# A change to a kernel

A Trainium2 kernel in raw Bass. Each change is traced through the code before it is run; then its result is given, and at the end why.

## The inputs

From the reference program:

~~~python
kernel_name = 'mk_seq_preln_d1_jaxref_r8_daf3a8'
~~~

The reference program's inputs, by name, type and shape:

~~~text
L0_attn_x: float32 [1, 2048, 256]
L0_attn_global_tokens: float32 [1, 16, 256]
L0_attn_ln_scale: float32 [256]
L0_attn_ln_bias: float32 [256]
L0_attn_Wq: float32 [256, 256]
L0_attn_Wk: float32 [256, 256]
L0_attn_Wv: float32 [256, 256]
L0_attn_Wo: float32 [256, 256]
L0_ffn_gate_w: float32 [64, 256]
L0_ffn_w_gate: float32 [64, 176, 256]
L0_ffn_w_up: float32 [64, 176, 256]
L0_ffn_w_down: float32 [64, 256, 176]
L0_ffn_sh_gate: float32 [352, 256]
L0_ffn_sh_up: float32 [352, 256]
L0_ffn_sh_down: float32 [256, 352]
~~~

## The kernel

This version passes the check below. Parts that the changes do not touch are left out, as marked.

~~~python
from contextlib import ExitStack
from itertools import groupby
import concourse.bass as bass
from concourse import mybir
F32 = mybir.dt.float32
BF16 = mybir.dt.bfloat16
I32 = mybir.dt.int32
U32 = mybir.dt.uint32
ALU = mybir.AluOpType
ACT = mybir.ActivationFunctionType
AX = mybir.AxisListType
P = 128
T, D = 2048, 256
NT = T // P
DC = D // P
H, HD, G, WIN = 16, 16, 16, 32
BLK = 64
NB = P // BLK
WK = WIN + BLK
NK = WK + G
RG = 4
NJ = H // RG
HV = HD + 1
EX, TOPK, F, FS = 64, 6, 176, 352
CAP = 2 * ((T * TOPK + EX - 1) // EX)
MAIN = 256
TPE = CAP // P
FT = F - P
W1C = 2 * P + 64 + FT
META = D
ROW = 272
ZW = 2176
ZN = EX * P * ROW // (P * ZW)
LN_EPS = 1e-5
SM_SCALE = float(HD) ** -0.5
# ... lines 36 to 41 stand in the diff
NPAIR = (NT - NL - NTL) // 2
NTP = NTL // 2
NQ = NT // 4
WARM = (10, 3, 2)
PIECES = ((0, 1), (1, 3), (4, 4), (8, 4), (12, 4))
NORMED = (0, 1, NQ, 2 * NQ)
BY_DVE = range(2, 6)
FSP = FC * P
AHEAD = 12
FIXED = UN
LEVELS = ((1, 128), (2, 124), (2, 120), (1, 116), (1, 112), (8, 108), (8, 104), (7, 100), (8, 96), (7, 92),
          (2, 88), (7, 84), (3, 80), (2, 76), (1, 72))
BY_RANK = [P] * FIXED + [h for n, h in LEVELS for _ in range(n)]
RUNS = ((0, 20), (44, EX), (20, 44))
RANKS = [r for first, end in RUNS for r in range(first, end)]
HALF = [BY_RANK[r] for r in RANKS]
KEY = 1 << 18
WSLOT = 2 * W1C + 2 * D
class Step:
    def __init__(self, off, i=None, coef=0):
        self.off, self.i, self.coef = off, i, coef
    def __add__(self, n):
        return Step(self.off + n, self.i, self.coef)
    def __sub__(self, n):
        return self + -n
    def times(self, per, n=0):
        const = per * self.off + n
        return const if self.i is None else self.i * (per * self.coef) + const
    def turn(self, per, n=0, ring=UN):
        const = per * (self.off // ring) + n
        return const if self.i is None else self.i * (per * self.coef // ring) + const
    @property
    def slot(self):
        return self.off % UN
    @property
    def odd(self):
        return self.off % 2
    def first(self, n=1):
        return self.i is None and self.off < n
def build(nc, x, glob, ln_s, ln_b, wq, wk, wv, wo, gate, w1, w2, shg, shu, shd, out):
    rows = nc.dram_tensor("expert_rows", (EX * CAP, ROW), F32, kind="Internal").ap()
    acc_b = nc.dram_tensor("acc_b", (T, D), F32, kind="Internal").ap()
    with ExitStack() as ctx:
        def sb(name, shape, dt=F32):
            return ctx.enter_context(nc.sbuf_tensor(name, shape, dt))
        def sem(name):
            return ctx.enter_context(nc.semaphore(name))
        def sem2(name, n=2):
            return [sem(f"{name}{j}") for j in range(n)]
        PS = ctx.enter_context(nc.psum_tensor("PS", [P, 8, 512], F32))
        passed = sem("passed")
        def hold(e, sm, value):
            e.wait_ge(sm, value)
            if not isinstance(value, int):
                e.sem_inc(passed, 1)
# ... lines 97 to 105 left out
        wq_s, wk_s, wv_s, wo_s = (sb(n, [P, DC, D]) for n in ("wq_s", "wk_s", "wv_s", "wo_s"))
# ... lines 107 to 109 left out
        shd_s = sb("shd_s", [P, 3, D])
        XN = sb("XN", [P, 2, D])
# ... lines 112 to 131 left out
        SMX = sb("SMX", [P, NT * D])
        SM = SMX[:, 0:2 * H * NK].rearrange("p (t h k) -> p t h k", t=2, h=H)
        XA = SMX[:, 0:NTL * D].rearrange("p (t d) -> p t d", t=NTL)
# ... lines 135 to 137 left out
        AO = sb("AO", [P, 2, D])
        AOT = sb("AOT", [P, 2, DC, P])
        X1 = sb("X1", [P, NT, D])
        XR = sb("XR", [P, UN, ROW])
# ... lines 142 to 145 left out
        etop = sb("etop", [P, TOPK])
# ... lines 147 to 151 left out
        hot = sb("hot", [P, 2, TOPK, EX], BF16)
        half = sb("half", [P, TOPK // 2, EX], BF16)
        hotp = sb("hotp", [P, TOPK, EX])
        M = sb("M", [P, 2, EX], BF16)
        Macc = sb("Macc", [P, EX], BF16)
        place = sb("place", [P, TOPK])
        over = sb("over", [P, TOPK])
        slotf = sb("slotf", [P, TOPK])
        slot = sb("slot", [P, UN, TOPK], I32)
        expert_col = sb("expert_col", [EX, P])
        tie = sb("tie", [EX, EX])
        room = sb("room", [1, EX])
        rank_at = sb("rank_at", [EX, EX])
        count_e = sb("count_e", [EX, 1])
        diag = sb("diag", [EX, EX])
        key_row = sb("key_row", [EX, EX])
        key_col = sb("key_col", [EX, 1])
        above = sb("above", [EX, EX])
        rank = sb("rank", [EX, 1])
        at_rank = sb("at_rank", [EX, EX])
        by_rank = sb("by_rank", [P, EX])
        ids = sb("ids", [1, EX], I32)
        excess = sb("excess", [1, EX])
        most = sb("most", [1, 1])
        spill = sb("spill", [1, 1])
        crowded = sb("crowded", [1, 1], I32)
        TH = sb("TH", [P, FC, P])
        SG1 = sb("SG1", [P, FC, P])
        SH = sb("SH", [P, FC, P])
        TH2 = sb("TH2", [P, FC, 2 * P])
        SG2 = sb("SG2", [P, FC, 2 * P])
        SH2 = sb("SH2", [P, FC, 2 * P])
        W1 = sb("W1", [P, UN, DC, W1C])
        W2 = sb("W2", [P, UN, 2, D])
# ... lines 186 to 197 stand in the diff
        VW_flat = VW[:, :, :, :, :].rearrange("p u n h v -> p (u n h v)")
        lent = [(XB_flat, k) for k in range(3)] + [(zero[:, :], 0)] + [(SMX[:, :], k) for k in range(3)] + [(VW_flat, 0)]
        def w1_home(j):
            if j < UN:
                return W1[:, j]
            flat, k = lent[j - UN]
            return flat[:, k * WSLOT:k * WSLOT + 2 * W1C].rearrange("p (c n) -> p c n", c=DC)
        def w2_home(j):
            if j < UN:
                return W2[:, j]
            flat, k = lent[j - UN]
            return flat[:, k * WSLOT + 2 * W1C:(k + 1) * WSLOT].rearrange("p (t d) -> p t d", t=2)
        W1S = [w1_home(j) for j in range(AHEAD)]
        W2S = [w2_home(j) for j in range(AHEAD)]
        gkv_loaded, wq_loaded = sem("gkv_loaded"), sem("wq_loaded")
        ln_loaded, wog_loaded = sem("ln_loaded"), sem("wog_loaded")
        ident_ready, mask_ready = sem("ident_ready"), sem("mask_ready")
        sh_loaded = sem("sh_loaded")
        init_done = sem("init_done")
        dconst = sem("dconst")
        zero_ready, tile_zeroed = sem("zero_ready"), sem2("tile_zeroed", TPE)
        glob_done, glob_evac, glob_values = sem("glob_done"), sem("glob_evac"), sem("glob_values")
        x_loaded = sem2("x_loaded", len(PIECES))
        dve_l = sem("dve_l")
# ... lines 222 to 228 left out
        vw_loaded = sem2("vw_loaded", UN)
# ... lines 230 to 232 left out
        ao_ready, x2_ready = sem("ao_ready"), sem("x2_ready")
        var_ready, rstd_ready = sem("var_ready"), sem("rstd_ready")
        x2t_done, x2t_evac = sem("x2t_done"), sem("x2t_evac")
        gate_done, pos_done = sem("gate_done"), sem("pos_done")
        gmax_ready, gexp_ready, topi_ready = sem("gmax_ready"), sem("gexp_ready"), sem("topi_ready")
        choice_ready, wts_ready = sem("choice_ready"), sem("wts_ready")
        m_ready, macc_ready = sem("m_ready"), sem("macc_ready")
        pos_read = sem("pos_read")
        token_ready = sem("token_ready")
        slot_ready, slot_stored = sem("slot_ready"), sem2("slot_stored", UN)
        cnt_done, order_const = sem("cnt_done"), sem("order_const")
        rank_ready, order_done, order_ready = sem("rank_ready"), sem("order_done"), sem("order_ready")
        routed = sem("routed")
        g_done, u_done = sem("g_done"), sem("u_done")
        tanh_ready, sg_ready = sem("tanh_ready"), sem("sg_ready")
        g2_done, u2_done, d2_done = sem("g2_done"), sem("u2_done"), sem("d2_done")
        th2_ready, sg2_ready, sh2_ready = sem("th2_ready"), sem("sg2_ready"), sem("sh2_ready")
        sh_mul, shd_done, sh_add = sem("sh_mul"), sem("shd_done"), sem("sh_add")
        b_ready, out_filled = sem("b_ready"), sem("out_filled")
        ew_loaded = sem2("ew_loaded", AHEAD)
        w2_doubled = sem("w2_doubled")
        idx_ready = sem("idx_ready")
        xg_loaded = sem2("xg_loaded", UN)
        dve_e = sem("dve_e")
        et_done, et_evac = sem("et_done"), sem("et_evac")
# ... lines 258 to 264 stand in the diff
        S_ps = PS[:, 0:4, 0:NJ * NK].rearrange("p g (j k) -> p g j k", j=NJ)
        SM_v = SM[:, :, :, :].rearrange("p t (g j) k -> p t g j k", g=RG)
        PT_ps = PS[0:NK, 0:4, :].rearrange("p g (j q) -> p g j q", j=NJ)
        AOT_ps = PS[:, 4, 0:D].rearrange("p (c q) -> p c q", c=DC)
        XT_ps = PS[:, 4, D:2 * D].rearrange("p (c q) -> p c q", c=DC)
        O_ps = PS[:, 4, 0:H * HV].rearrange("p (h v) -> p h v", h=H)
        X2T_ps = PS[:, 5, 0:D].rearrange("p (c q) -> p c q", c=DC)
        gate_ps = PS[:, 5, D:D + EX]
        pos_ps = PS[:, 5, D + EX:D + 2 * EX]
        cnt_ps = PS[:, 5, D + 2 * EX:D + 3 * EX]
        order_ps = PS[:, 5, 0:EX]
        sorted_ps = PS[0:1, 5, EX:2 * EX]
        down_ps = PS[:, 6, 0:D]
        V_ps = PS[:, 6, 0:D]
        WO_ps = PS[:, 6, D:2 * D]
        last_pos_ps = PS[:, 6, 0:EX]
        u_ps = PS[:, 6, 0:FSP].rearrange("p (f t) -> p f t", f=FC)
        Q_ps = PS[:, 7, 0:D].rearrange("p (c q) -> p c q", c=DC)
        K_ps = PS[:, 7, D:2 * D].rearrange("p (c q) -> p c q", c=DC)
        g_ps = PS[:, 7, 0:FSP].rearrange("p (f t) -> p f t", f=FC)
        LB, LP, LC, LD, LE, LF = 1, 2, 3, 4, 5, 6
        def steps(step):
            for j in range(max(LP + NT + NPAIR + 1, NT + LF)):
                step(j)
# ... lines 289 to 297 left out
        def pair_ps(first, h):
            n = (2 - h) * 2 * P
            return PS[:, first + h, 0:n].rearrange("p (f t) -> p f t", t=2 * P)
# ... lines 301 to 304 left out
        def in_flight(engine, step, even):
            if not even:
                for p in range(EX):
                    step(Step(p))
                return
            for p in range(AHEAD):
                step(Step(p))
            with engine.Fori(0, EX // AHEAD - 2) as i:
                for j in range(AHEAD):
                    step(Step(AHEAD + j, i, AHEAD))
            for p in range(AHEAD * (EX // AHEAD - 1), EX):
                step(Step(p))
        def rest_in_flight(engine, step):
            with engine.Fori(0, EX // AHEAD) as i:
                for j in range(AHEAD):
                    step(Step(EX + j, i, AHEAD))
            for p in range(EX + EX // AHEAD * AHEAD, 2 * EX):
                step(Step(p))
        def has(e, end):
            return e.i is not None or 0 <= e.off < end
        def even_half(e):
            return P
        def graded_half(e):
            return HALF[e.off]
        def moved(half):
# ... lines 330 to 337 stand in the diff
            return v[b * P:(b + n) * P, :].rearrange("(t p) d -> p t d", p=P)
        TAIL = (4, 7)
        NE = 3
        ctx.enter_context(nc.allow_low_precision(reason="whole numbers up to 16"))
        block = ctx.enter_context(nc.Block())
        def zero_piece(engine, t, k):
            dst = rows.rearrange("(e t p) r -> t e (p r)", t=TPE, p=P)[t].rearrange("e (h w) -> e h w", h=2)
            return engine.dma_start(dst[:, :, k * ZW:(k + 1) * ZW], zero[:, :])
        @block.sync
        def _(sp):
            def piece(q):
                t, n = PIECES[q]
                sp.dma_start(X1[:, t:t + n, :], x[t * P:(t + n) * P, :].rearrange("(t p) d -> p t d", p=P))\
                  .then_inc(x_loaded[q], 16)
            piece(0)
            sp.dma_start(lns[:, 0, :], ln_s).then_inc(ln_loaded, 16)
            sp.dma_start(lns[:, 1, :], ln_b).then_inc(ln_loaded, 16)
            for q in range(1, len(PIECES)):
                piece(q)
            chunk = "(c p) n -> p c n"
            for dst, src in ((wo_s, wo), (gate_s, gate)):
                sp.dma_start(dst[:, :, :], src.rearrange(chunk, p=P)).then_inc(wog_loaded, 16)
            sp.dma_start(shg_s[:, :, 0:FS], shg.rearrange(chunk, p=P)).then_inc(sh_loaded, 16)
            sp.dma_start(shu_s[:, :, 0:FS], shu.rearrange(chunk, p=P)).then_inc(sh_loaded, 16)
            sp.dma_start(shd_s[:, 0:2, :], shd[0:2 * P, :].rearrange(chunk, p=P)).then_inc(sh_loaded, 16)
            sp.dma_start(shd_s[0:FS - 2 * P, 2, :], shd[2 * P:FS, :]).then_inc(sh_loaded, 16)
            def weights(e, j):
                sp.dma_start(W1S[j], w1[bass.ds(e, 1)].rearrange("e p c n -> p (e c) n")).then_inc(ew_loaded[j], 16)
                sp.dma_start(W2S[j][:, 0, :], w2[bass.ds(e, 1), 0:P].rearrange("e p n -> p (e n)")).then_inc(ew_loaded[j], 16)
                sp.dma_start(W2S[j][0:FT, 1, :], w2[bass.ds(e, 1), P:F].rearrange("e p n -> p (e n)"))\
                  .then_inc(ew_loaded[j], 16)
            slots = rows.rearrange("(e s) r -> e s r", e=EX)
            def expert_rows(e, j, first, nt, half=P):
                h = moved(half)
                sp.dma_start(XG[0:h, j, 0:nt, :],
                             slots[bass.ds(e, 1), first:first + nt * h, :].rearrange("e (p t) r -> p (e t) r", t=nt))\
                  .then_inc(xg_loaded[j], 16)
            def expert(p):
                return sp.value_load(ids[0:1, bass.ds(p, 1)], min_val=0, max_val=EX - 1)
# ... lines 377 to 401 left out
            for j in range(FIXED, AHEAD - 2):
                weights(expert(j), j)
            full = sp.value_load(crowded[0:1, 0:1], min_val=0, max_val=T)
            with sp.If(full < 1):
                for p in range(EX - UN):
# ... lines 407 to 410 left out
                    if p < 2:
                        weights(expert(AHEAD - 2 + p), AHEAD - 2 + p)
                    if p + AHEAD < EX:
                        sp.wait_ge(dn_done, p + 1)
                        weights(expert(p + AHEAD), p % AHEAD)
            with sp.Else():
                for j in range(AHEAD - 2, AHEAD):
                    weights(expert(j), j)
                with sp.Fori(0, EX // AHEAD - 1) as i:
                    for j in range(AHEAD):
                        hold(sp, et_done, i * AHEAD + (j + 1))
                        hold(sp, idx_ready, i * AHEAD + (j + 1))
                        expert_rows(expert(i * AHEAD + (j + UN)), j % UN, 0, 2)
                        hold(sp, dn_done, i * AHEAD + (j + 1))
                        weights(expert(i * AHEAD + (j + AHEAD)), j)
                for p in range(EX - EX % AHEAD - AHEAD, EX - UN):
# ... lines 427 to 429 left out
                    if p + AHEAD < EX:
                        sp.wait_ge(dn_done, p + 1)
                        weights(expert(p + AHEAD), p % AHEAD)
                def rest(p, j):
                    hold(sp, idx_ready, p + (EX - UN + 1))
                    hold(sp, dn_done, p + (EX - UN + 1))
                    e = expert(p)
                    expert_rows(e, j % UN, MAIN, 1)
                    weights(e, j % AHEAD)
                with sp.Fori(0, EX // AHEAD) as i:
                    for j in range(AHEAD):
                        rest(i * AHEAD + j, EX + j)
                for p in range(EX - EX % AHEAD, EX):
# ... lines 443 to 453 left out
        def _(pe):
            def warm(n):
                for _ in range(n):
                    pe.matmul(PS[0:WK, 5, 0:P], ident[:, 0:WK], ident[:, :], start=True, stop=True)
            pe.wait_ge(ident_ready, 1)
            warm(WARM[0])
            def global_keys():
                pe.wait_ge(gkv_loaded, 16 * 3)
                for c in range(DC):
                    for d in range(DC):
                        mm = pe.matmul(PS[:, 0, c * G:(c + 1) * G], wk_s[:, d, c * P:(c + 1) * P], gT[:, d, :],
                                       start=(d == 0), stop=(d == DC - 1))
                mm.then_inc(glob_done, 1)
            def global_values():
                for d in range(DC):
                    mm = pe.matmul(PS[WK:NK, 5, 0:D], gT[:, d, :], wv_s[:, d, :], start=(d == 0), stop=(d == DC - 1),
# ... lines 470 to 485 left out
            def step(s):
# ... lines 487 to 514 left out
                if live(a):
# ... lines 516 to 530 left out
                    elif a < LP:
# ... lines 532 to 657 left out
            def pair_down(p):
# ... lines 659 to 664 left out
                for t in range(2):
                    for f in range(FC):
                        mm = pe.matmul(PS[:, ps, t * D:(t + 1) * D], hid[:, f, t * P:(t + 1) * P], shd_s[:, f, :],
# ... lines 668 to 769 left out
            full = pe.value_load(crowded[0:1, 0:1], min_val=0, max_val=T)
            def experts(nt, end, half):
                def rows_t(e):
                    h = half(e)
                    pe.wait_ge(xg_loaded[e.slot], e.turn(16, 16))
                    if not e.first(2):
                        pe.wait_ge(et_evac, e.times(1, -1))
                    for t in range(nt):
                        for d in range(DC):
                            mm = pe.transpose(PS[:, e.odd, d * MAIN + t * h:d * MAIN + (t + 1) * h],
                                              XG[0:h, e.slot, t, d * P:(d + 1) * P], ident[0:h, 0:h])
                    mm.then_inc(et_done, 1)
                def hidden(e):
                    j, q, n = home(e), e.odd, nt * half(e)
                    pe.wait_ge(ew_loaded[j], e.turn(48, 48, AHEAD))
# ... lines 785 to 787 left out
                    for u in range(2):
                        for d in range(DC):
                            mm = pe.matmul(PS[:, 2 + q, u * MAIN:u * MAIN + n], W1S[j][:, d, u * P:(u + 1) * P],
                                           XET[:, q, d, 0:n], start=(d == 0), stop=(d == DC - 1))
                    mm.then_inc(gu_done, 1)
                    for d in range(DC):
                        mm = pe.matmul(PS[0:W1C - 2 * P, TAIL[q], 0:n], W1S[j][:, d, 2 * P:W1C], XET[:, q, d, 0:n],
                                       start=(d == 0), stop=(d == DC - 1))
                    mm.then_inc(gt_done, 1)
                def down(e):
                    j, q, h = home(e), e.odd, half(e)
# ... lines 799 to 801 left out
                    if not e.first():
                        pe.wait_ge(y_ready, sums_before(e, nt))
                    c = slice(q * D, (q + 1) * D)
                    for t in range(nt):
                        pe.matmul(PS[0:h, 5 + t, c], HE[:, q, 0, t * h:(t + 1) * h], W2S[j][:, 0, :], start=True, stop=False)
                    for t in range(nt):
                        r = slice(64 * t, 64 * t + FT)
                        mm = pe.matmul(PS[0:h, 5 + t, c], HE[r, q, 1, t * h:(t + 1) * h], W2S[j][r, 1, :],
                                       start=False, stop=True)
                    mm.then_inc(dn_done, 1)
                def step(e):
                    if has(e + 1, end):
                        hidden(e + 1)
                    if has(e + 2, end):
# ... lines 816 to 847 left out
        def _(act):
# ... lines 849 to 863 left out
            def globals_in():
                act.wait_ge(glob_done, 1)
                gk = PS[:, 0, 0:DC * G].rearrange("p (c g) -> p c g", c=DC)
# ... lines 867 to 882 left out
            def queries_keys(a):
# ... lines 884 to 886 left out
                for e in range(2):
                    act.mul(QT[:, a % 2, :, :, e, :], Q_ps.rearrange("p c (k q) -> p c k q", k=NB), parity[:, e:e + 1])
# ... lines 889 to 895 left out
            def step(s):
                a, b1, b2, c, d1, d2, e1 = (s - k for k in (0, LB, LP, LC, LD, LE, LE))
                if s == LF + 1:
                    na = T // P * D // 4
# ... lines 900 to 952 left out
                if live(d1):
# ... lines 954 to 959 left out
                    act.activation(etop[:, :], top[:, 0:TOPK], ACT.Exp, bias=gmax[:, 0:1], accum_out=esum[:, 0:1])
# ... lines 961 to 975 left out
            def router_exps(d1):
# ... lines 977 to 979 left out
                act.activation(etop[:, :], top[:, 0:TOPK], ACT.Exp, bias=gmax[:, 0:1], accum_out=esum[:, 0:1])
# ... lines 981 to 990 left out
            pt_copies(B, 0)
            pt_copies(B, 2)
            router_exps(B - 2)
            pair_tanh(0)
            rows_out(B - 1)
            attended_out(B)
            router_exps(B - 1)
            pair_tanh(1)
            rows_out(B)
            router_exps(B)
            for p in range(2, NPAIR):
                pair_tanh(p)
            act.wait_ge(order_ready, 1)
            full = act.value_load(crowded[0:1, 0:1], min_val=0, max_val=T)
            def experts(nt, end, half):
                def silus(e):
                    q, n = e.odd, nt * half(e)
                    act.wait_ge(gu_done, e.times(1, 1))
                    if not e.first(2):
                        act.wait_ge(h_ready, e.times(2, -2))
                    act.activation(SL[:, q, 0, 0:n], PS[:, 2 + q, 0:n], ACT.Silu).then_inc(silu_ready, 1)
                    act.wait_ge(gt_done, e.times(1, 1))
                    act.activation(SL[0:FT, q, 1, 0:n], PS[0:FT, TAIL[q], 0:n], ACT.Silu).then_inc(silu_ready, 1)
                def weighted(e):
# ... lines 1015 to 1025 stand in the diff
                    act.copy(W2S[j][64:64 + FT, 1, :], W2S[j][0:FT, 1, :]).then_inc(w2_doubled, 1)
                def step(e):
                    if has(e + 1, end):
                        silus(e + 1)
                    weighted(e)
                    if nt == 2 and has(e + 2, end):
                        doubled(e + 2)
                if nt == 1:
                    silus(Step(EX))
                    rest_in_flight(act, step)
                    return
                doubled(Step(0))
                doubled(Step(1))
                silus(Step(0))
                in_flight(act, step, half is even_half)
            def closing():
                for p in range(NPAIR, NPAIR + NTP):
                    for h, fs in pair_halves():
                        act.wait_ge(g2_done, 2 * p + h + 1)
                        if p > NPAIR:
                            act.wait_ge(sh2_ready, 2 * (p - 1) + h + 1)
                        elif p > 0:
                            act.wait_ge(sg2_ready, 2 * (p - 1) + h + 1)
                        act.activation(TH2[:, fs, :], pair_ps(0, h), ACT.Silu).then_inc(th2_ready, 1)
            with act.If(full < 1):
# ... lines 1051 to 1058 left out
        def _(dve):
# ... lines 1060 to 1064 left out
            dve.tensor_reduce(parity[:, :], ident[:, :].rearrange("p (b e d) -> p e b d", e=2, d=HD), AX.XY, ALU.add)\
               .then_inc(dconst, 2)
            class Chain:
                def __init__(self, sem, s, per, base=0):
                    self.sem, self.s, self.per, self.n, self.base = sem, s, per, 0, base
                def __call__(self, ins, held=False):
# ... lines 1071 to 1073 left out
                    if held:
                        hold(dve, self.sem, value)
                    else:
                        dve.wait_ge(self.sem, value)
                def end(self):
# ... lines 1079 to 1090 left out
            def global_values():
                dve.wait_ge(glob_done, 2)
                for t in range(UN):
                    for k in range(NB):
                        i = dve.tensor_copy(VW[WK:NK, t, k, :, 0:HD], PS[WK:NK, 5, 0:D].rearrange("p (h v) -> p h v", h=H))
                i.then_inc(glob_values, 1)
            def clear():
                dve.memset(Macc[:, :], 0.0)
                dve.memset(ones[:, :], 1.0)
                dve.memset(XR[:, :, META:ROW], 0.0)
# ... lines 1101 to 1106 left out
            def link(ins):
                linked[0] += 1
                ins.then_inc(dve_l, 1)
                dve.wait_ge(dve_l, linked[0])
# ... lines 1111 to 1113 left out
            def residual(c):
# ... lines 1115 to 1118 left out
                signal(dve.scalar_tensor_tensor(out=x1, in0=x1, scalar=res_scale[:, c:c + 1], in1=WO_ps,
                                                op0=ALU.mult, op1=ALU.add), x1_ready, c + 1)
# ... lines 1121 to 1124 left out
                dve.tensor_scalar(veps[:, :], mv3[:, 1:2], LN_EPS, None, ALU.add).then_inc(var_ready, 1)
            def weights(d2):
                wts = XR[:, d2 % UN, META + TOPK:META + 2 * TOPK]
                dve.wait_ge(gexp_ready, d2 + 1)
                link(dve.scalar_tensor_tensor(out=wsum[:, :], in0=gsum[:, :], scalar=1e-20, in1=esum[:, :],
                                              op0=ALU.mult, op1=ALU.add))
                link(dve.reciprocal(winv[:, :], wsum[:, :]))
                dve.tensor_scalar(wts, etop[:, :], winv[:, 0:1], None, ALU.mult).then_inc(wts_ready, 1)
            def marks(d2, ps=pos_ps):
                dve.wait_ge(pos_done, d2 + 1)
                signal(dve.tensor_tensor(hotp[:, :, :], hot[:, d2 % 2],
                                         ps.unsqueeze(1).broadcast_to([P, TOPK, EX]), ALU.mult), pos_read, d2 + 1)
# ... lines 1137 to 1143 left out
            def slots(d2):
                link(dve.tensor_reduce(place[:, :], hotp[:, :, :], AX.X, ALU.add))
                link(dve.tensor_scalar(over[:, :], place[:, :], float(CAP - 1), float(BIG), ALU.is_gt, ALU.mult))
                link(dve.scalar_tensor_tensor(out=slotf[:, :], in0=XR[:, d2 % UN, META:META + TOPK], scalar=float(CAP),
                                              in1=place[:, :], op0=ALU.mult, op1=ALU.add))
                if d2 >= UN:
                    dve.wait_ge(slot_stored[d2 % UN], 96 * (d2 // UN))
                signal(dve.tensor_tensor(slot[:, d2 % UN, :], slotf[:, :], over[:, :], ALU.add), slot_ready, d2 + 1)
            def lists(d1):
                idx = XR[:, d1 % UN, META:META + TOPK]
                link(dve.tensor_copy(idx, topi[:, 0:TOPK]))
                if d1 >= 2:
                    dve.wait_ge(macc_ready, d1 - 1)
                n = TOPK // 2
                link(dve.tensor_tensor(hot[:, d1 % 2], iota_e[:, :].unsqueeze(1).broadcast_to([P, TOPK, EX]),
                                       idx.unsqueeze(2).broadcast_to([P, TOPK, EX]), ALU.is_equal))
                link(dve.tensor_tensor(half[:, :, :], hot[:, d1 % 2, 0:n, :], hot[:, d1 % 2, n:2 * n, :], ALU.add))
                link(dve.tensor_tensor(half[:, 0, :], half[:, 0, :], half[:, 1, :], ALU.add))
                signal(dve.tensor_tensor(M[:, d1 % 2, :], half[:, 0, :], half[:, 2, :], ALU.add), m_ready, d1 + 1)
            def rows(c):
# ... lines 1164 to 1167 left out
                dve.tensor_scalar(XR[:, c % UN, 0:D], X1[:, c, :], mv3[:, 0:1], rstd3[:, 0:1],
# ... lines 1169 to 1176 left out
            def step(s):
                b1, b2, c, d1, d2, e1, e2 = (s - k for k in (LB, LP, LC, LD, LE, LE, LF))
                if live(b1):
# ... lines 1180 to 1184 left out
                    for g in range(RG):
# ... lines 1186 to 1192 left out
                        dve.scalar_tensor_tensor(out=sm, in0=sp_, scalar=SM_SCALE,
                                                 in1=mk,
                                                 op0=ALU.mult, op1=ALU.add).then_inc(s_read, 1)
                if early(e2):
                    dve.wait_ge(shd_done, e2 + 1)
                    dve.scalar_tensor_tensor(out=X1[:, e2, :], in0=down_ps, scalar=res_shift[:, e2:e2 + 1], in1=X1[:, e2, :],
                                             op0=ALU.add, op1=ALU.add).then_inc(sh_add, 1)
                if live(b1):
                    for k in range(2):
# ... lines 1202 to 1205 left out
                        dve.tensor_reduce(smax[:, b1 % 2, h], SM[:, b1 % 2, h, :], AX.X, ALU.max, negate=True)\
                           .then_inc(max_ready, 1)
                if live(b1) and b1 + 2 in BY_DVE:
# ... lines 1209 to 1211 left out
                    dve.tensor_scalar(XN[:, n % 2, :], X1[:, n, :], scale1[:, n:n + 1], shift1[:, n:n + 1],
                                      ALU.mult, ALU.add).then_inc(xn_by_dve, 1)
# ... lines 1214 to 1221 left out
                if early(e1):
# ... lines 1223 to 1225 left out
                    dve.scalar_tensor_tensor(out=SG1[:, :, :], in0=TH[:, :, :], scalar=1.0, in1=g_ps,
                                             op0=ALU.add, op1=ALU.mult).then_inc(sg_ready, 1)
# ... lines 1228 to 1249 left out
            def pair_add(p):
                dve.wait_ge(d2_done, p + 1)
                for t in range(2):
                    b = NL + 2 * p + t
                    dve.scalar_tensor_tensor(out=X1[:, b, :], in0=PS[:, pair_home(p)[1], t * D:(t + 1) * D],
                                             scalar=res_shift[:, b:b + 1], in1=X1[:, b, :],
                                             op0=ALU.add, op1=ALU.add).then_inc(sh_add, 1)
            def pair_product(p):
                for h, fs in pair_halves():
# ... lines 1259 to 1261 left out
                    dve.scalar_tensor_tensor(out=SG2[:, fs, :], in0=TH2[:, fs, :], scalar=1.0, in1=pair_ps(0, h),
                                             op0=ALU.add, op1=ALU.mult).then_inc(sg2_ready, 1)
# ... lines 1264 to 1305 left out
            def ranks():
# ... lines 1307 to 1310 left out
                link(dve.tensor_reduce(count_e[:, :], diag[:, :], AX.X, ALU.add))
                link(dve.scalar_tensor_tensor(out=key_row[:, :], in0=cnt_ps[0:EX, :], scalar=float(EX), in1=tie[:, :],
                                              op0=ALU.mult, op1=ALU.add))
                link(dve.tensor_tensor(diag[:, :], key_row[:, :], eye, ALU.mult))
                link(dve.tensor_reduce(key_col[:, :], diag[:, :], AX.X, ALU.add))
                link(dve.tensor_scalar(above[:, :], key_row[:, :], key_col[:, 0:1], None, ALU.is_gt))
                link(dve.tensor_reduce(rank[:, :], above[:, :], AX.X, ALU.add))
                dve.tensor_scalar(at_rank[:, :], rank_at[:, :], rank[:, 0:1], None, ALU.is_equal).then_inc(rank_ready, 1)
            def order():
                dve.wait_ge(order_done, 1)
                link(dve.tensor_tensor(excess[:, :], sorted_ps, room[:, :], ALU.subtract))
                link(dve.tensor_reduce(most[:, :], excess[:, :], AX.X, ALU.max))
                link(dve.tensor_scalar(spill[:, :], most[:, :], 0.0, None, ALU.max))
                link(dve.tensor_copy(crowded[:, :], spill[:, :]))
                link(dve.tensor_copy(ids[:, :], order_ps[0:1, :]))
                dve.tensor_copy(by_rank[:, :], order_ps).then_inc(order_ready, 1)
            for p in range(3, NPAIR):
                if p == 3:
                    ranks()
                pair_product(p)
                if p == 3:
                    order()
                pair_hidden(p)
                if p < NPAIR - 1:
                    pair_add(p - 1)
            dve.wait_ge(order_ready, 1)
            full = dve.value_load(crowded[0:1, 0:1], min_val=0, max_val=T)
# ... lines 1338 to 1357 stand in the diff
                    n = nt * half(e)
                    dve.wait_ge(et_done, e.times(1, 1))
                    if not e.first(2):
                        dve.wait_ge(gt_done, e.times(1, -1))
                    dve.tensor_copy(XET[:, e.odd, :, 0:n],
                                    PS[:, e.odd, :].rearrange("p (c n) -> p c n", c=DC)[:, :, 0:n]).then_inc(et_evac, 1)
                def product(e):
                    q, n = e.odd, nt * half(e)
                    dve.wait_ge(silu_ready, e.times(2, 1))
                    if not e.first(2):
                        dve.wait_ge(dn_done, e.times(1, -1))
                    dve.tensor_tensor(HE[:, q, 0, 0:n], SL[:, q, 0, 0:n], PS[:, 2 + q, MAIN:MAIN + n], ALU.mult)\
                       .then_inc(h_ready, 1)
                def tail_products(e):
                    q, h = e.odd, half(e)
                    dve.wait_ge(silu_ready, e.times(2, 2))
                    for t in range(nt):
                        c = slice(t * h, (t + 1) * h)
                        i = dve.tensor_tensor(HE[64 * t:64 * t + FT, q, 1, c], SL[0:FT, q, 1, c],
                                              PS[64:64 + FT, TAIL[q], c], ALU.mult)
                    i.then_inc(h_ready, 1)
                def step(e):
                    if has(e + 1, end):
                        product(e + 1)
                    if has(e + 2, end):
                        rows_t(e + 2)
                    if has(e + 1, end):
# ... lines 1385 to 1405 left out
            def closing():
# ... lines 1407 to 1411 left out
                signal(dve.tensor_tensor(X1[:, NT - NTL:NT, :], XA[:, :, :], XB[:, 0:NTL, :], ALU.add), rest_summed, 1)
# ... lines 1413 to 1423 left out
        def _(pool):
            count = [0]
            def link(ins):
                count[0] += 1
                ins.then_inc(cst, 1)
                pool.wait_ge(cst, count[0])
# ... lines 1430 to 1436 left out
            def norms(first, n):
# ... lines 1438 to 1440 left out
                link(pool.tensor_scalar(vt1[:, r], var, 1.0 + LN_EPS, LN_EPS * LN_EPS, ALU.mult, ALU.add))
# ... lines 1442 to 1444 left out
            def residual_norms(first, n):
                r = slice(first, first + n)
                var, p = mv1[:, r, 1], power[:, 0:n]
                link(pool.tensor_scalar(rt2[:, r], var, LN_EPS, None, ALU.add))
                link(pool.tensor_tensor(rt1[:, r], rt2[:, r], p, ALU.pow))
                pool.tensor_tensor(res_shift[:, r], neg1[:, r], rt1[:, r], ALU.mult)
                pool.tensor_scalar(res_scale[:, r], rt1[:, r], 1.0, None, ALU.add).then_inc(res_ready, 1)
            norms(0, 1)
            pool.memset(tri[:, :], 1.0)
            link(pool.memset(mask[:, :, :], 0.0))
            for e in range(2):
                mk = mask[e * BLK:(e + 1) * BLK, :, 0:WK]
                link(pool.affine_select(out=mk, in_=mk, compare_op=ALU.is_gt, fill=NEG, base=0,
                                        pattern=[[0, NB], [1, WK]], channel_multiplier=-1))
                link(pool.affine_select(out=mk, in_=mk, compare_op=ALU.is_ge, fill=NEG, base=WIN,
                                        pattern=[[0, NB], [-1, WK]], channel_multiplier=1))
            pool.memset(mask[:, 0, 0:WIN], NEG).then_inc(mask_ready, 1)
            norms(1, NQ - 1)
            link(pool.affine_select(out=tri[:, :], in_=tri[:, :], compare_op=ALU.is_gt, fill=0.0, base=0,
                                    pattern=[[1, P]], channel_multiplier=-1))
            pool.wait_ge(zero_ready, 1)
            pool.wait_ge(wq_loaded, 16)
            pool.wait_ge(wog_loaded, 16 * 2)
            for k in range(ZN):
                zero_piece(pool, 0, k).then_inc(tile_zeroed[0], 16)
            norms(NQ, NQ)
            norms(2 * NQ, 2 * NQ)
            residual_norms(0, NQ)
            residual_norms(NQ, NT - NQ)
# ... lines 1474 to 1479 stand in the diff
                pool.tensor_scalar(tie[:, 0:FIXED], tie[:, 0:FIXED], float(KEY), None, ALU.mult)
                first = 0
                for h, run in groupby(HALF):
                    n = len(list(run))
                    pool.memset(room[:, first:first + n], 2.0 * h)
                    first += n
                first = 0
                for rank_0, end in RUNS:
                    n = end - rank_0
                    pool.iota(rank_at[:, first:first + n], pattern=[[1, n]], base=rank_0, channel_multiplier=0,
                              allow_small_or_imprecise_dtypes=True)
                    first += n
                pool.iota(tie[:, FIXED:EX], pattern=[[-1, EX - FIXED]], base=EX - 1 - FIXED, channel_multiplier=0,
                          allow_small_or_imprecise_dtypes=True).then_inc(order_const, 1)
            def step(s):
                b1, c, d1, d2 = s - LB, s - LC, s - LD, s - LE
                def root(c):
                    pool.wait_ge(var_ready, c + 1)
                    if c > 0:
                        pool.wait_ge(x2_ready, c)
                    pool.tensor_tensor(rstd3[:, :], veps[:, :], power[:, 0:1], ALU.pow).then_inc(rstd_ready, 1)
                if live(c) and c < NT - 1:
                    root(c)
                if s == LF + 3:
# ... lines 1504 to 1507 left out
                if live(d1):
                    if d1 >= UN:
                        pool.wait_ge(slot_stored[d1 % UN], 96 * (d1 // UN))
                    pool.tensor_copy(XR[:, d1 % UN, META + 2 * TOPK:META + 2 * TOPK + 1], token1[:, d1:d1 + 1])\
                        .then_inc(token_ready, 1)
                if live(d2):
# ... lines 1514 to 1517 left out
                    pool.tensor_tensor(Macc[:, :], Macc[:, :], M[:, d2 % 2, :], ALU.add).then_inc(macc_ready, 1)
# ... lines 1519 to 1521 left out
                    pool.wait_ge(wts_ready, d2 + 1)
                    pool.wait_ge(token_ready, d2 + 1)
                    if live(b1 + 1):
                        pool.wait_ge(s_done, 2 * (b1 + 2))
                    elif b1 >= NT:
                        pool.wait_ge(pv_done, RG * NT)
                    for k in range(TOPK):
                        if c == NT - 1 and k == TOPK // 2:
                            root(c)
                        pool.indirect_dma_start(rows, bass.IndirectOffsetOnAxis(ap=slot[:, d2 % UN, k:k + 1], axis=0),
                                                XR[:, d2 % UN, :], None, bounds_check=EX * CAP - 1,
                                                oob_is_err=False).then_inc(slot_stored[d2 % UN], 16)
            steps(step)
            for t in range(UN):
                pool.wait_ge(slot_stored[t], 96 * NT // UN)
            pool.sem_inc(routed, 1)
            def fill(b, n):
                pool.dma_start(tokens(out, b, n), X1[:, b:b + n, :]).then_inc(out_filled, 16)
            pool.wait_ge(x1_ready, NT)
            fill(NT - NTL, NTL)
            pool.wait_ge(sh_add, 2 * NQ)
            fill(0, 2 * NQ)
            pool.wait_ge(order_ready, 1)
            full = pool.value_load(crowded[0:1, 0:1], min_val=0, max_val=T)
# ... lines 1546 to 1559 stand in the diff
            def main_even(e):
                main(e, P)
            def main_graded(e):
                main(e, moved(HALF[e.off]))
# ... lines 1564 to 1577 stand in the diff
                pool.dma_start(piece(out), piece(acc_b), accum_op=ALU.add, max_dma_last_dim=4096).then_inc(folded, 16)
            with pool.If(full < 1):
                in_flight(pool, main_graded, False)
            with pool.Else():
                in_flight(pool, main_even, True)
                landed(2)
                rest_in_flight(pool, rest)
                landed(3)
            landed(2)
            pool.sem_inc(adds_closed, 1)
            fold()
            pool.wait_ge(folded, 16)
def kernel(**inputs):
    import numpy as _np
    import concourse.bacc as _bacc
    from concourse import mybir as _mybir
    from concourse.bass_utils import run_bass_kernel_spmd as _run
    a = {k: _np.asarray(v) for k, v in inputs.items()}
    wg = a["L0_ffn_w_gate"].transpose(0, 2, 1)
    wu = a["L0_ffn_w_up"].transpose(0, 2, 1)
    w1 = _np.zeros((EX, D, W1C), wg.dtype)
    w1[:, :, 0:P] = wg[:, :, 0:P]
    w1[:, :, P:2 * P] = wu[:, :, 0:P]
    w1[:, :, 2 * P:2 * P + FT] = wg[:, :, P:F]
    w1[:, :, 2 * P + 64:W1C] = wu[:, :, P:F]
    data = [
        ("x", a["L0_attn_x"].reshape(T, D)), ("glob", a["L0_attn_global_tokens"].reshape(G, D).T),
        ("ln_s", a["L0_attn_ln_scale"].reshape(DC, P).T), ("ln_b", a["L0_attn_ln_bias"].reshape(DC, P).T),
        ("wq", a["L0_attn_Wq"].T), ("wk", a["L0_attn_Wk"].T), ("wv", a["L0_attn_Wv"].T), ("wo", a["L0_attn_Wo"].T),
        ("gate", a["L0_ffn_gate_w"].T),
        ("w1", w1.reshape(EX, DC, P, W1C).transpose(0, 2, 1, 3)),
        ("w2", a["L0_ffn_w_down"].transpose(0, 2, 1)),
        ("shg", a["L0_ffn_sh_gate"].T), ("shu", a["L0_ffn_sh_up"].T), ("shd", a["L0_ffn_sh_down"].T),
# ... lines 1611 to 1617 left out
    args.append(nc.dram_tensor("out", (T, D), F32, kind="ExternalOutput").ap())
    build(nc, *args)
    r = _run(nc, [arrays], core_ids=[0])
    return r.results[0]["out"].reshape(1, T, D)
~~~

## The check

Each version is built for the chip and then run in the instruction-level simulator with its race detector on. The run must end, and the outputs must be finite and agree with the reference within bounds. A version can fail by a data race, a semaphore race, a deadlock, NaN or inf, wrong values, a read of memory that it has not written, or a refusal by the build. The simulator fills memory that was never written with NaN and refuses most reads of bytes that still belong to an earlier tile.

## Change 1, to the kernel above

~~~diff
--- before.py
+++ after.py
@@ -36,6 +36,7 @@
 NEG = -1e30
 BIG = 1 << 15
 UN = 4
+YS = 6
 FC = 3
 NL = 2
 NTL = 4
@@ -186,12 +187,12 @@
         XG = sb("XG", [P, UN, 2, ROW])
         XET = sb("XET", [P, 2, DC, MAIN])
         hit = sb("hit", [P, 2, TOPK])
-        wsel = sb("wsel", [P, UN, 2])
+        wsel = sb("wsel", [P, AHEAD, 2])
         lost = sb("lost", [P, 2])
-        dest = sb("dest", [P, UN, 2], I32)
+        dest = sb("dest", [P, AHEAD, 2], I32)
         SL = sb("SL", [P, 2, 2, MAIN])
         HE = sb("HE", [P, 2, 2, MAIN])
-        YE = sb("YE", [P, UN, 2, D])
+        YE = sb("YE", [P, YS, 2, D])
         zero = sb("zero", [P, ZW])
         XB = sb("XB", [P, NT, D])
         XB_flat = XB[:, :, :].rearrange("p t d -> p (t d)")
@@ -258,7 +259,7 @@
         gu_done, gt_done = sem("gu_done"), sem("gt_done")
         silu_ready, h_ready = sem("silu_ready"), sem("h_ready")
         dn_done, y_ready = sem("dn_done"), sem("y_ready")
-        y_stored = sem2("y_stored", UN)
+        y_stored = sem2("y_stored", YS)
         adds_closed, rest_loaded, rest_summed = sem("adds_closed"), sem("rest_loaded"), sem("rest_summed")
         folded, out_stored = sem("folded"), sem("out_stored")
         cst = sem("cst")
@@ -330,8 +331,12 @@
             return (half + 15) // 16 * 16
         def home(e):
             return e.off % AHEAD
+        def y_home(e):
+            return e.off % YS
+        def y_uses(j, end=EX):
+            return (end - 1 - j) // YS + 1
         def adds_before(e, nt):
-            return e.turn(32) if nt == 2 else e.turn(16, 16 * EX // UN)
+            return e.turn(32, 0, YS) if nt == 2 else e.turn(16, 16 * y_uses(y_home(e)), YS)
         def sums_before(e, nt):
             return e.times(2) if nt == 2 else e.times(1, EX)
         def tokens(v, b, n):
@@ -1015,11 +1020,11 @@
                     h = half(e)
                     act.wait_ge(dn_done, e.times(1, 1))
                     act.wait_ge(idx_ready, e.times(1, 1))
-                    if not e.first(UN):
-                        act.wait_ge(y_stored[e.slot], adds_before(e, nt))
+                    if not e.first(YS):
+                        act.wait_ge(y_stored[y_home(e)], adds_before(e, nt))
                     for t in range(nt):
-                        act.mul(YE[0:h, e.slot, t, :], PS[0:h, 5 + t, e.odd * D:(e.odd + 1) * D],
-                                wsel[0:h, e.slot, t:t + 1]).then_inc(y_ready, 1)
+                        act.mul(YE[0:h, y_home(e), t, :], PS[0:h, 5 + t, e.odd * D:(e.odd + 1) * D],
+                                wsel[0:h, home(e), t:t + 1]).then_inc(y_ready, 1)
                 def doubled(e):
                     j = home(e)
                     act.wait_ge(ew_loaded[j], e.turn(48, 48, AHEAD))
@@ -1338,20 +1343,22 @@
             def experts(nt, end, half):
                 def choices(e):
                     h = moved(half(e))
-                    j = e.slot
+                    j, k = e.slot, home(e)
                     link = Chain(dve_e, e, NE)
                     dve.wait_ge(xg_loaded[j], e.turn(16, 16))
-                    if not e.first(UN):
-                        dve.wait_ge(y_stored[j], adds_before(e, nt))
-                    idx, wts = (XG[0:h, j, 0:nt, META + k * TOPK:META + (k + 1) * TOPK] for k in range(2))
+                    if nt == 1:
+                        dve.wait_ge(y_stored[y_home(e)], adds_before(e, nt))
+                    elif not e.first(AHEAD):
+                        dve.wait_ge(y_stored[y_home(e)], e.turn(32, -32, YS))
+                    idx, wts = (XG[0:h, j, 0:nt, META + n * TOPK:META + (n + 1) * TOPK] for n in range(2))
                     token = XG[0:h, j, 0:nt, META + 2 * TOPK]
                     hh = hit[0:h, 0:nt, :]
                     which = e if nt == 2 else e - EX
                     link(dve.scalar_tensor_tensor(out=hh, in0=idx, scalar=by_rank[0:h, bass.ds(which.times(1), 1)], in1=wts,
                                                   op0=ALU.is_equal, op1=ALU.mult))
-                    link(dve.tensor_reduce(wsel[0:h, j, 0:nt], hh, AX.X, ALU.add))
+                    link(dve.tensor_reduce(wsel[0:h, k, 0:nt], hh, AX.X, ALU.add))
                     link(dve.tensor_scalar(lost[0:h, 0:nt], token, 0.0, float(BIG), ALU.is_equal, ALU.mult))
-                    dve.scalar_tensor_tensor(out=dest[0:h, j, 0:nt], in0=lost[0:h, 0:nt], scalar=-1.0, in1=token,
+                    dve.scalar_tensor_tensor(out=dest[0:h, k, 0:nt], in0=lost[0:h, 0:nt], scalar=-1.0, in1=token,
                                              op0=ALU.add, op1=ALU.add).then_inc(idx_ready, 1)
                     link.end()
                 def rows_t(e):
@@ -1474,6 +1481,7 @@
             for k in range(ZN):
                 zero_piece(pool, 1, k).then_inc(tile_zeroed[1], 16)
             def order_constants():
+                pool.memset(YE[:, UN:YS, :, :], 0.0)
                 pool.iota(expert_col[:, :], pattern=[[0, P]], base=0, channel_multiplier=1, allow_small_or_imprecise_dtypes=True)
                 link(pool.iota(tie[:, 0:FIXED], pattern=[[-1, FIXED]], base=FIXED, channel_multiplier=0,
                                allow_small_or_imprecise_dtypes=True))
@@ -1546,14 +1554,14 @@
             def added(e, target, nt, h):
                 for t in range(nt):
                     hold(pool, y_ready, sums_before(e, nt) + (t + 1))
-                    pool.indirect_dma_start(target, bass.IndirectOffsetOnAxis(ap=dest[0:h, e.slot, t:t + 1], axis=0),
-                                            YE[0:h, e.slot, t, :], None, bounds_check=T - 1, oob_is_err=False,
-                                            compute_op=ALU.add).then_inc(y_stored[e.slot], 16)
+                    pool.indirect_dma_start(target, bass.IndirectOffsetOnAxis(ap=dest[0:h, home(e), t:t + 1], axis=0),
+                                            YE[0:h, y_home(e), t, :], None, bounds_check=T - 1, oob_is_err=False,
+                                            compute_op=ALU.add).then_inc(y_stored[y_home(e)], 16)
             def main(e, h):
                 hold(pool, idx_ready, e.times(1, 1))
                 if not e.first(2):
                     before = e - 2
-                    hold(pool, y_stored[before.slot], before.turn(32, 32))
+                    hold(pool, y_stored[y_home(before)], before.turn(32, 32, YS))
                 elif e.odd:
                     pool.wait_ge(out_filled, 16 * 3)
                 added(e, out if e.odd else acc_b, 2, h)
@@ -1564,14 +1572,15 @@
             def rest(e):
                 hold(pool, idx_ready, e.times(1, 1))
                 before = e - 1
-                hold(pool, y_stored[before.slot], before.turn(16, 16 * EX // UN + 16))
+                hold(pool, y_stored[y_home(before)], before.turn(16, 16 * y_uses(y_home(before)) + 16, YS))
                 added(e, acc_b, 1, P)
             pool.wait_ge(sh_add, 3 * NQ)
             fill(2 * NQ, NQ)
             pool.wait_ge(b_ready, 16)
             def landed(nt):
-                for j in range(UN):
-                    pool.wait_ge(y_stored[j], 16 * nt * EX // UN)
+                for j in range(YS):
+                    uses = y_uses(j) if nt == 2 else y_uses(j, 2 * EX)
+                    pool.wait_ge(y_stored[j], 16 * (uses + y_uses(j)))
             def fold():
                 def piece(v):
                     return v[0:(NT - NTL) * P, :].rearrange("(p n) d -> p (n d)", p=P).rearrange("p (k w) -> p k w", w=4 * D)
~~~

### Trace

1. The hunks in order.
 - Constant `YS = 6`.
 - `wsel` and `dest` grow from 4 to 12 slots, and `YE` from 4 to 6.
 - `y_stored` becomes 6 semaphores.
 - `y_home`, `y_uses` and a new `adds_before` appear.
 - ACT `weighted` indexes `YE` by `y_home` and `wsel` by `home`, and waits on `y_stored[y_home(e)]` from e=6 on.
 - DVE `choices` writes `wsel`/`dest` at `home(e)` and waits only from e=12 (nt=2), or always (nt=1).
 - Pool gets `memset(YE[:, UN:YS])` in `order_constants`.
 - Pool `added`, `main`, `rest` and `landed` are re-indexed.

2. Slot arithmetic inside loops. `turn` adds `i * (per * coef // ring)`. With coef 12 and ring 6, per=32 gives 64 for each trip, which is two uses of 32. Per=16 gives 32, which is two uses of 16. `y_home` uses only `off`, and 12 is a multiple of both 6 and 12, so slots stay fixed over trips of `Fori`. In the rest loop off is 64+j, and the step is again 12. This closes.

3. Counts. `y_uses(j)` is `(63 - j)//6 + 1`: 11 for j=0..3 and 10 for j=4,5, total 64.
 - For nt=2, `adds_before` is `32*(off//6)`. e=6 waits for 32 on slot 0, which is exactly the two DMAs of e=0. e=63 (slot 3) waits for 320, ten uses.
 - For nt=1, e=64 (slot 4) waits for 160+160=320, ten uses of 32. e=70 (slot 4) waits for 176+160=336, which adds the single 16 of e=64.
 The totals agree.

4. `main`: e=2 waits `y_stored[0]` at 32; e=8 has before=6 and waits slot 0 at 64; e=63 has before=61, slot 1, and 32*10+32=352, eleven uses. Each is the full count of both DMAs of e-2, so two accumulates of one parity into `out` or `acc_b` never overlap across experts. The Trainium skill (DMA page) says an accumulating DMA beside another access of the same bytes must wait for the earlier semaphore; that wait is kept.

5. `rest`: e=64 has before=63, slot 3: 160+176+16=352=32*11. e=65 has before=64: 160+160+16=336. In trip i=1, e=76 has before=75, slot 3: 32+352=384; actual is 352 plus 16 for e=69 and 16 for e=75. This is exact.

6. `landed(2)` waits for `16*(U+U)`: 352 or 320. `landed(3)` uses `y_uses(j,128)`: j=0 and j=1 give 22, j=2..5 give 21, total 128. Slot 0 gets 16*(22+11)=528, which is 352 plus 11 rest adds (66,...,126). Slot 4 gets 16*(21+10)=496, which is 320 plus 11 (64,...,124). All values are reachable, so there is no hang.

7. Can different increments meet one wait? The DMA page warns that two DMAs in flight on one semaphore may fill each other's count. Both DMAs of one e share `y_stored[y_home]`, but every wait asks for both together. The DMAs of e+6 start only after `y_ready` from `weighted(e+6)`, and that follows `act.wait_ge(y_stored[y_home(e)], adds_before(e, nt))`, the full count of e. So no count mixes two uses of a slot.

8. `dest` and `wsel` reuse. In nt=2, `choices(12)` writes slot 0, last used by e=0. It waits `y_stored[0]` at `e.turn(32, -32, YS)` = 64-32 = 32, which means e=0 has landed. e=17 (home 5, y slot 5) waits 32*2-32=32 and gets e=5. e=63 (home 3, y slot 3) waits 320-32=288=nine uses (3..51), so e=51 is included and is the previous user of home 3. For the first loop trip, e=12+j with i=0 gives the same numbers, and i adds 64. That wait covers the DMA's read of `dest`, and ACT's read of `wsel` precedes `y_ready`, which precedes the DMA. In nt=1, the wait is on e-6, later than e-12 on the same y slot. Both rings close.

9. What went with the removed e-4 wait in `choices`? `hit` and `lost` stay on DVE under `link`. `XG` is protected by the loader's `idx_ready` and `et_done`, not by `y_stored`: the last DVE instruction reads `token` and increments `idx_ready`, and the printed SP loop waits `idx_ready` at e+1 before loading e+4. `XET` and `HE` have `gt_done` and `dn_done`. PSUM banks 5 and 6 have PE's `y_ready` wait. Lines 407 to 410 and 427 to 429 are left out but unchanged. Nothing printed leaned on the old wait.

10. Could the new waits deadlock? DVE at e waits for e-12, or e-6 in rest; ACT waits for e-6. The former distance was 4, so every wait points further back. No cycle arises.

11. Rows read but never written. ACT writes `YE[0:h]` with h=half(e), while the DMA reads `moved(HALF)` rows, rounded up to 16. The first four entries of `HALF` are P (`BY_RANK = [P] * FIXED`), so slots 0..3 are written in full on first use. e=4 is rank 4, 128 rows: full. e=5 is rank 5, 124 rows, moved 128: rows 124..127 of slot 5 would be NaN on first read. The new memset covers `YE[:, 4:6]`. Later users find finite old rows; rows without a token get dest BIG-1, past `T - 1`, and are dropped. `dest` and `wsel` are written for 0:moved rows by the same e, so the larger rings expose no unwritten entry.

12. Is that memset ordered before ACT's write of slot 4? It carries no increment. It precedes, on the Pool queue, `link(pool.iota(tie...))` and the iota that increments `order_const`. The Trainium skill says GpSimd is strict FIFO per Q7, and an instruction completes only when all eight cores report, so each core has done its share of the memset before its share of the last iota. `tie` and `room` feed `ranks` and `order`, which need `order_const` (the wait itself is in left-out lines), and `order_ready` follows. ACT waits `order_ready` before its experts. The Pool DMA reads slot 5 only after `y_ready`. The memset has no neighbour reading its bytes. Pool writing SBUF fp32 is legal.

13. Names: in `choices`, the generator's `n` has its own scope and leaves `j`, `k` intact. `e.first(AHEAD)` is false for e with `i`, all of which have off≥12. `y_home` and `y_uses` exist before `adds_before` is called.

14. Space: `YE` adds 2*2*256*4=4096 bytes per partition, `wsel` and `dest` 64 each: 4224 bytes. The printed buffers come to about 156 KiB, and several allocations are left out, so the total cannot be formed. Two semaphores more is small beside the 256 on the core, of which some are reserved.

15. Weighing: all counts, ring distances and first reads close. The riskiest new access is the DMA read of `YE` slot 5 rows 124..127, closed by `pool.memset(YE[:, UN:YS, :, :], 0.0)`. The dropped `choices` wait is closed by `e.turn(32, -32, YS)`. What remains is unseen SBUF space. The forecast is that the version passes.

Verdict before the run: it passes the check (chance of passing: 90 in 100).

### Result

The version passed the check.

## Why change 1 passed

A near version read memory that it had not written, or went out of bounds:

~~~text
RuntimeError: Attempt to read data for sbuf tensor YE (id: 104) accessed memory that's partially uninitialized
~~~

From that version to this one:

~~~diff
--- before.py
+++ after.py
@@ -1482,4 +1482,5 @@
                 zero_piece(pool, 1, k).then_inc(tile_zeroed[1], 16)
             def order_constants():
+                pool.memset(YE[:, UN:YS, :, :], 0.0)
                 pool.iota(expert_col[:, :], pattern=[[0, P]], base=0, channel_multiplier=1, allow_small_or_imprecise_dtypes=True)
                 link(pool.iota(tie[:, 0:FIXED], pattern=[[-1, FIXED]], base=FIXED, channel_multiplier=0,
~~~

The weak point is a first read of `YE`. `weighted` writes only `YE[0:h, y_home(e), t, :]` with h = `half(e)`, while `added` reads h rounded up by `(half + 15) // 16 * 16`. `BY_RANK` gives 128 rows to ranks 0 to 4 and 124 to rank 5, and `HALF` begins with ranks 0 to 19.

With four slots, experts 0 to 3 filled every slot with 128 rows before a shorter half came. With `YS = 6`, expert 5 is the first user of slot 5: ACT writes rows 0 to 123 and the add reads rows 0 to 127. Expert 4 fills slot 4.

`pool.memset(YE[:, UN:YS, :, :], 0.0)` writes those four rows. The near version differs by that line alone, and its message, `sbuf tensor YE` with memory "partially uninitialized", fits them. The message names no slot, so expert 5 is the likely reader.

The rule, from the message and the check, is that an indirect add's read of its source may touch no unwritten byte, even in rows whose `dest` is past `T - 1` and is dropped. Later users of a slot find finite old rows.

That the memset comes before ACT's write rests on Pool queue order, `order_const` and `order_ready`. The wait on `order_const` is not among the printed lines.

On a chip. No chip run of this version is shown, and a pass in the simulator leaves that open.

The trace in hindsight. The forecast was right. Step 11 decided it: it named slot 5, rows 124..127 and the memset. The near version's message bears out the unwritten read of `YE` and the need for the memset; the slot and the rows follow from the code, since the message names neither.

One number is false. Step 14 says the printed buffers "come to about 156 KiB"; recounted, they come to about 154,000 bytes, near 150 KiB. Its growth figure of 4224 bytes is right, and the passing build settles the space doubt.

The counts in steps 3 to 6 and 8 recount correctly, for example 384 for expert 76 and 288 for expert 63. The pass bears out only those of the branch that ran. The near version's fault needs rows that ACT leaves unwritten, which happens only with `graded_half` under `full < 1`, so with the same inputs the `nt == 1` counts, 384 among them, and `landed(3)` were not exercised and rest on the recount alone.

Step 12 rests on left-out lines, as it says, for the wait on `order_const`; the place where `order_constants` is called is not printed either. Step 9 leans in part on left-out loader lines.

To carry over. When a ring of buffers gains slots, list the first user of each new slot and compare the rows it writes with the rows its reader moves, since a rounded-up read may have relied on full-height first users of the old slots.
